# Cross-attention matmuls widened from 77 to 128 partitions: score weights, score output and the probability-value product

A Trainium2 kernel in raw Bass, reviewed for correctness before it was run.

## The reference

~~~python
import numpy as np
import jax
import jax.numpy as jnp
def _softmax(x, axis=-1):
    return jax.nn.softmax(x, axis=axis)
def _gelu(x):
    return jax.nn.gelu(x, approximate=True)
def _silu(x):
    return jax.nn.silu(x)
def _sigmoid(x):
    return jax.nn.sigmoid(x)
def _layernorm(x, axis=-1, eps=1e-05):
    m = jnp.mean(x, axis=axis, keepdims=True)
    v = jnp.var(x, axis=axis, keepdims=True)
    return (x - m) / jnp.sqrt(v + eps)
def _scatter_add(tgt, idx, src, axis=0):
    return tgt.at[idx].add(src)
def _segment_sum(src, seg, n):
    return jax.ops.segment_sum(src, seg, n)
kernel_name = 'mk_xattn_seq_d1_seqx_r4_59fe81'
def setup_inputs(seed: int=0):
    np.random.seed(seed)
    _w = jnp.asarray
    def _rec_inputs():
        import jax
        import jax.numpy as jnp
        _rk = jax.random.key(seed)
        x = -0.0002928 + 1 * jax.random.normal(jax.random.fold_in(_rk, 1), (2, 1024, 256), jnp.float32)
        _lenS = 1024 - jax.random.randint(jax.random.fold_in(_rk, 7), (2,), 0, max(1, 1024 // 4) + 1, jnp.int32)
        _lenS2 = 77 - jax.random.randint(jax.random.fold_in(_rk, 8), (2,), 0, max(1, 77 // 4) + 1, jnp.int32)
        _ctx_1024P = jax.random.normal(jax.random.fold_in(_rk, 11), (2, 16, 256), jnp.float32)
        _ctx_1024c = jax.random.dirichlet(jax.random.fold_in(_rk, 511), 0.3 * jnp.ones((16,), jnp.float32), (2, 77))
        _ctx_1024t = jnp.einsum('bsk,bkd->bsd', _ctx_1024c, _ctx_1024P)
        _ctx_1024t = _ctx_1024t * jax.lax.rsqrt(jnp.mean(jnp.square(_ctx_1024t)) + 1e-12) * 0.953939
        ctx_1024 = -1.39393e-06 + 0.999914 * (_ctx_1024t + 0.3 * jax.random.normal(jax.random.fold_in(_rk, 611), (2, 77, 256), jnp.float32))
        return (x, ctx_1024)
    x, ctx_1024 = _rec_inputs()
    def _L0_xattn_setup():
        import jax, jax.numpy as jnp
        import numpy as np
        B, T, TE, C, H = (2, 512, 512, 256, 16)
        DH = C // H
        EPS = 1e-05
        def _ln(x, g, b):
            mu = jnp.mean(x, axis=-1, keepdims=True)
            var = jnp.mean((x - mu) ** 2, axis=-1, keepdims=True)
            return (x - mu) * jax.lax.rsqrt(var + EPS) * g + b
        def _mha(xn, kv_src, Wq, bq, Wk, bk, Wv, bv, causal):
            q = jnp.einsum('btc,hcd->bhtd', xn, Wq) + bq[None, :, None, :]
            k = jnp.einsum('bsc,hcd->bhsd', kv_src, Wk) + bk[None, :, None, :]
            v = jnp.einsum('bsc,hcd->bhsd', kv_src, Wv) + bv[None, :, None, :]
            scale = DH ** (-0.5)
            scores = jnp.einsum('bhtd,bhsd->bhts', q, k) / scale
            if causal:
                Tq, Ts = (scores.shape[-2], scores.shape[-1])
                mask = jnp.tril(jnp.ones((Tq, Ts), dtype=bool))
                scores = jnp.where(mask[None, None], scores, -jnp.inf)
            attn = jax.nn.softmax(scores, axis=-1)
            out = jnp.einsum('bhts,bhsd->bhtd', attn, v)
            b_, h_, t_, d_ = out.shape
            return out.transpose(0, 2, 1, 3).reshape(b_, t_, h_ * d_)
        key = jax.random.key(seed)
        ks = jax.random.split(key, 24)
        s = 0.02
        d = {'x': jax.random.normal(ks[0], (B, T, C), jnp.float32), 'encoder_out': jax.random.normal(ks[1], (B, TE, C), jnp.float32), 'Wq_s': jax.random.normal(ks[2], (H, C, DH)) * s, 'bq_s': jnp.zeros((H, DH)), 'Wk_s': jax.random.normal(ks[3], (H, C, DH)) * s, 'bk_s': jnp.zeros((H, DH)), 'Wv_s': jax.random.normal(ks[4], (H, C, DH)) * s, 'bv_s': jnp.zeros((H, DH)), 'W1': jax.random.normal(ks[5], (C, C)) * s, 'b1': jnp.zeros((C,)), 'g1': jnp.ones((C,)), 'be1': jnp.zeros((C,)), 'Wq_c': jax.random.normal(ks[6], (H, C, DH)) * s, 'bq_c': jnp.zeros((H, DH)), 'Wk_c': jax.random.normal(ks[7], (H, C, DH)) * s, 'bk_c': jnp.zeros((H, DH)), 'Wv_c': jax.random.normal(ks[8], (H, C, DH)) * s, 'bv_c': jnp.zeros((H, DH)), 'W2': jax.random.normal(ks[9], (C, C)) * s, 'b2': jnp.zeros((C,)), 'g2': jnp.ones((C,)), 'be2': jnp.zeros((C,)), 'g3': jnp.ones((C,)), 'be3': jnp.zeros((C,)), 'Wf1': jax.random.normal(ks[10], (C, 4 * C)) * s, 'bf1': jnp.zeros((4 * C,)), 'Wf2': jax.random.normal(ks[11], (4 * C, C)) * s, 'bf2': jnp.zeros((C,))}
        return d
    _L0_xattn_all = _L0_xattn_setup()
    _L0_xattn_in = {k: v for k, v in _L0_xattn_all.items() if k in ('Wq_s', 'bq_s', 'Wk_s', 'bk_s', 'Wv_s', 'bv_s', 'W1', 'b1', 'g1', 'be1', 'Wq_c', 'bq_c', 'Wk_c', 'bk_c', 'Wv_c', 'bv_c', 'W2', 'b2', 'g2', 'be2', 'g3', 'be3', 'Wf1', 'bf1', 'Wf2', 'bf2')}
    del _L0_xattn_all
    return {'x': x, 'ctx_1024': ctx_1024, 'L0_xattn_Wq_s': _L0_xattn_in['Wq_s'], 'L0_xattn_bq_s': _L0_xattn_in['bq_s'], 'L0_xattn_Wk_s': _L0_xattn_in['Wk_s'], 'L0_xattn_bk_s': _L0_xattn_in['bk_s'], 'L0_xattn_Wv_s': _L0_xattn_in['Wv_s'], 'L0_xattn_bv_s': _L0_xattn_in['bv_s'], 'L0_xattn_W1': _L0_xattn_in['W1'], 'L0_xattn_b1': _L0_xattn_in['b1'], 'L0_xattn_g1': _L0_xattn_in['g1'], 'L0_xattn_be1': _L0_xattn_in['be1'], 'L0_xattn_Wq_c': _L0_xattn_in['Wq_c'], 'L0_xattn_bq_c': _L0_xattn_in['bq_c'], 'L0_xattn_Wk_c': _L0_xattn_in['Wk_c'], 'L0_xattn_bk_c': _L0_xattn_in['bk_c'], 'L0_xattn_Wv_c': _L0_xattn_in['Wv_c'], 'L0_xattn_bv_c': _L0_xattn_in['bv_c'], 'L0_xattn_W2': _L0_xattn_in['W2'], 'L0_xattn_b2': _L0_xattn_in['b2'], 'L0_xattn_g2': _L0_xattn_in['g2'], 'L0_xattn_be2': _L0_xattn_in['be2'], 'L0_xattn_g3': _L0_xattn_in['g3'], 'L0_xattn_be3': _L0_xattn_in['be3'], 'L0_xattn_Wf1': _L0_xattn_in['Wf1'], 'L0_xattn_bf1': _L0_xattn_in['bf1'], 'L0_xattn_Wf2': _L0_xattn_in['Wf2'], 'L0_xattn_bf2': _L0_xattn_in['bf2']}
def reference(x, ctx_1024, L0_xattn_Wq_s, L0_xattn_bq_s, L0_xattn_Wk_s, L0_xattn_bk_s, L0_xattn_Wv_s, L0_xattn_bv_s, L0_xattn_W1, L0_xattn_b1, L0_xattn_g1, L0_xattn_be1, L0_xattn_Wq_c, L0_xattn_bq_c, L0_xattn_Wk_c, L0_xattn_bk_c, L0_xattn_Wv_c, L0_xattn_bv_c, L0_xattn_W2, L0_xattn_b2, L0_xattn_g2, L0_xattn_be2, L0_xattn_g3, L0_xattn_be3, L0_xattn_Wf1, L0_xattn_bf1, L0_xattn_Wf2, L0_xattn_bf2):
    import jax
    import jax.numpy as jnp
    def _L0_xattn_ref(x, encoder_out, Wq_s, bq_s, Wk_s, bk_s, Wv_s, bv_s, W1, b1, g1, be1, Wq_c, bq_c, Wk_c, bk_c, Wv_c, bv_c, W2, b2, g2, be2, g3, be3, Wf1, bf1, Wf2, bf2):
        import jax, jax.numpy as jnp
        import numpy as np
        B, T, TE, C, H = (2, 512, 512, 256, 16)
        DH = C // H
        EPS = 1e-05
        def _ln(x, g, b):
            mu = jnp.mean(x, axis=-1, keepdims=True)
            var = jnp.mean((x - mu) ** 2, axis=-1, keepdims=True)
            return (x - mu) * jax.lax.rsqrt(var + EPS) * g + b
        def _mha(xn, kv_src, Wq, bq, Wk, bk, Wv, bv, causal):
            q = jnp.einsum('btc,hcd->bhtd', xn, Wq) + bq[None, :, None, :]
            k = jnp.einsum('bsc,hcd->bhsd', kv_src, Wk) + bk[None, :, None, :]
            v = jnp.einsum('bsc,hcd->bhsd', kv_src, Wv) + bv[None, :, None, :]
            scale = DH ** (-0.5)
            scores = jnp.einsum('bhtd,bhsd->bhts', q, k) / scale
            if causal:
                Tq, Ts = (scores.shape[-2], scores.shape[-1])
                mask = jnp.tril(jnp.ones((Tq, Ts), dtype=bool))
                scores = jnp.where(mask[None, None], scores, -jnp.inf)
            attn = jax.nn.softmax(scores, axis=-1)
            out = jnp.einsum('bhts,bhsd->bhtd', attn, v)
            b_, h_, t_, d_ = out.shape
            return out.transpose(0, 2, 1, 3).reshape(b_, t_, h_ * d_)
        xn1 = _ln(x, g1, be1)
        sa = _mha(xn1, xn1, Wq_s, bq_s, Wk_s, bk_s, Wv_s, bv_s, causal=True)
        x = x + (sa @ W1 + b1)
        xn2 = _ln(x, g2, be2)
        ca = _mha(xn2, encoder_out, Wq_c, bq_c, Wk_c, bk_c, Wv_c, bv_c, causal=False)
        x = x + (ca @ W2 + b2)
        xn3 = _ln(x, g3, be3)
        ff = jax.nn.relu(xn3 @ Wf1 + bf1) @ Wf2 + bf2
        return x + ff
    x = _L0_xattn_ref(x, ctx_1024, L0_xattn_Wq_s, L0_xattn_bq_s, L0_xattn_Wk_s, L0_xattn_bk_s, L0_xattn_Wv_s, L0_xattn_bv_s, L0_xattn_W1, L0_xattn_b1, L0_xattn_g1, L0_xattn_be1, L0_xattn_Wq_c, L0_xattn_bq_c, L0_xattn_Wk_c, L0_xattn_bk_c, L0_xattn_Wv_c, L0_xattn_bv_c, L0_xattn_W2, L0_xattn_b2, L0_xattn_g2, L0_xattn_be2, L0_xattn_g3, L0_xattn_be3, L0_xattn_Wf1, L0_xattn_bf1, L0_xattn_Wf2, L0_xattn_bf2)
    return x
_drawn_inputs = setup_inputs
def setup_inputs(seed=0):
    import zlib
    import numpy as np
    out = dict(_drawn_inputs(seed))
    spreads = {'L0_xattn_bq_s': (0.0, 0.8),
     'L0_xattn_bk_s': (0.0, 0.8),
     'L0_xattn_bv_s': (0.0, 0.1),
     'L0_xattn_b1': (0.0, 0.1),
     'L0_xattn_g1': (1.0, 0.6),
     'L0_xattn_be1': (0.0, 0.743),
     'L0_xattn_bq_c': (0.0, 0.41),
     'L0_xattn_bk_c': (0.0, 0.8),
     'L0_xattn_bv_c': (0.0, 0.273),
     'L0_xattn_b2': (0.0, 0.1),
     'L0_xattn_g2': (1.0, 0.6),
     'L0_xattn_be2': (0.0, 0.8),
     'L0_xattn_g3': (1.0, 0.555),
     'L0_xattn_be3': (0.0, 0.571),
     'L0_xattn_bf1': (0.0, 0.1),
     'L0_xattn_bf2': (0.0, 0.1)}
    factors = {}
    for name, (base, spread) in spreads.items():
        noise = np.random.default_rng([zlib.crc32(name.encode()), seed]).standard_normal(out[name].shape)
        drawn = base * np.exp(spread * noise) if base else spread * noise
        out[name] = jnp.asarray(drawn.astype(out[name].dtype))
    for name, factor in factors.items():
        out[name] = (out[name] * factor).astype(out[name].dtype)
    return out
~~~

## The kernel before

This version passed the check below.

Parts that the change does not touch are left out, as marked.

~~~python
from contextlib import ExitStack
import concourse.bass as bass
from concourse import mybir
ALU = mybir.AluOpType
ACT = mybir.ActivationFunctionType
AX = mybir.AxisListType
F32 = mybir.dt.float32
F32R = mybir.dt.float32r
BF16 = mybir.dt.bfloat16
P = 128
B, T, C, H, D = 2, 1024, 256, 16, 16
S_CTX = 77
FF = 4 * C
EPS = 1e-5
HI, LO = 0, 1
PASSES = [(HI, HI), (HI, LO), (LO, HI)]
KC = C // P
CHUNK = 512
CT = CHUNK // P
NCH = B * T // CHUNK
TILES = T // P
GH = 4
NG = B * H // GH
GW = GH * D
PARTS = 3
QP = [0, 0, 0, 1, 1, 2]
KP = [0, 1, 2, 0, 1, 0]
ROWS = D * len(QP)
Q_RUNS = [(0, 0, 3), (3, 1, 2), (5, 2, 1)]
K_RUNS = [(0, 0, 3), (3, 0, 2), (5, 0, 1)]
ROWS_S = ROWS + PARTS
SCALE = float(D) ** 0.5
NEG = -1e30
BANK = 512
M_BANKS = 3
S_BANKS = 3
P_SLOTS = 3
BQ_S, BK_S, BQ_C, BK_C, G1, BE1, G2, BE2, G3, BE3, BF1 = 0, 2, 4, 6, 8, 10, 12, 14, 16, 18, 20
NCOLS = 20 + FF // P
BV_S, B1, BV_C, B2, BF2 = range(5)
W1, WQ_C, W2 = 0, C, 2 * C
class Attention:
    def __init__(self, causal, keys, buffers, lead, gap, rows):
        self.causal, self.keys, self.nb = causal, keys, buffers
        self.kt = -(-keys // P)
# ... lines 46 to 135 left out
    def unit_width(self, u):
        ui, _, k = self.units[u]
        return min(BANK, self.steps[ui][1] - k * BANK)
    def unit_index(self, g, ui):
        return g * len(self.units) + self.first_unit(ui)
    def behind(self, what, g, u):
        lag, unit = self.moves[what]
        return g - lag if g >= lag and u == unit else None
    def left(self, what):
        return range(NG - self.moves[what][0], NG)
# ... lines 146 to 150 left out
SELF = Attention(True, T, buffers=3, lead=1.35, gap=0.12, rows=[(6.8, 6.9, 7.15), (7.3, 7.4, 7.6)])
CROSS = Attention(False, S_CTX, buffers=5, lead=2.3, gap=0.5, rows=[(7.05, 7.15, 7.55), (7.6, 7.7, 7.99)])
ACT_NORMS = [0, 1, 2, 3, 2 * NCH, 2 * NCH + 1]
SELF_EARLY = [14, 18, 22, 26, 30, 36, 44]
CROSS_EARLY = [12, 16]
# ... lines 156 to 158 left out
def build(nc, x, w_qkv, w_ctx, w_mid, w_f1, w_f2, ctx_t, cols, rows, out):
    x_d = x.rearrange("b t c -> (b t) c").rearrange("(n p) c -> p n c", p=P)
    out_d = out.rearrange("b t c -> (b t) c").rearrange("(n p) c -> p n c", p=P)
    q_dram = nc.dram_tensor("q_parts", (PARTS, NG, GW, T), BF16).ap()
    k_dram = nc.dram_tensor("k_parts", (PARTS, NG, GW, T), BF16).ap()
    qc_dram = nc.dram_tensor("qc_parts", (PARTS, NG, GW, T), BF16).ap()
    recip_dram = nc.dram_tensor("recip_rows", (2, NG // 2, 2 * GH, T), F32).ap()
    kc_dram = nc.dram_tensor("kc_parts", (PARTS, NG, GW, S_CTX), BF16).ap()
    with ExitStack() as ctx:
        def sb(name, shape, dt=F32):
            return ctx.enter_context(nc.sbuf_tensor(name, shape, dt))
        def sem(name):
            return ctx.enter_context(nc.semaphore(name))
# ... lines 172 to 181 left out
        recips = sb("recips", [P, T])
        sums = sb("sums", [P, 2 * GH * T // P])
        n_qkv, n_ctx = KC * 3 * C, KC * 2 * C
        wqkv = arena_h[:, 0:n_qkv].rearrange("p (k n) -> p k n", k=KC)
        wctx = arena_h[:, n_qkv:n_qkv + n_ctx].rearrange("p (k n) -> p k n", k=KC)
        ctxt = arena_h[:, n_qkv + n_ctx:n_qkv + n_ctx + KC * B * S_CTX].rearrange("p (k n) -> p k n", k=KC)
        with ExitStack() as self_only:
            arena_v = self_only.enter_context(nc.sbuf_tensor("arena_v", [P, NG * TILES * GW], F32))
        wf1_low = sb("wf1_low", [P, KC, FF], F32R)
        sb("wf2_place", [P, FF // P, C])
        v_self = arena_v[:, :].rearrange("p (g i c) -> p g i c", g=NG, i=TILES)
        wf1 = arena_v[:, 0:KC * FF].rearrange("p (k n) -> p k n", k=KC)
        wf2 = arena_v[:, KC * FF:2 * KC * FF].rearrange("p (k n) -> p k n", k=FF // P)
        v_ctx = sb("v_ctx", [S_CTX, NG, GW])
        wf1_high = sb("wf1_high", [P, KC, FF], F32R)
        wf1r = (wf1_high[:, :, :], wf1_low[:, :, :])
        v_group = sb("v_group", [P, 2, TILES, GH, 32])
        out_t = sb("out_t", [P, 2, T])
        max_a = sb("max_a", [P, 2, GH, TILES])
        max_b = sb("max_b", [P, 2, GH, 4])
        neg_m = sb("neg_m", [P, GH * TILES])
        neg_r = sb("neg_r", [P, GH * TILES])
        shift = sb("shift", [P, PARTS, GH * TILES], BF16)
        shift_t = sb("shift_t", [PARTS * GH * TILES, P], BF16)
        parts = sb("parts", [P, 4, PARTS, CHUNK], BF16)
        stats = sb("stats", [P, CT, 6])
        mean_var = sb("mean_var", [P, 2, CT, 2])
        veps = sb("veps", [P, 2, CT])
        rstd = sb("rstd", [P, 2, CT])
        neg_mean = sb("neg_mean", [P, 2, CT])
        xn = sb("xn", [P, 2, CT, C])
        with ExitStack() as attention_only:
            stacks = attention_only.enter_context(nc.sbuf_tensor("stacks", [ROWS_S, 6, GH, T], BF16))
            arena_p = attention_only.enter_context(nc.sbuf_tensor("arena_p", [P, P_SLOTS * GH * T], F32))
        q_stack = stacks[:, 0:5, :, :]
        k_self = stacks[:, 3:6, :, :]
        k_ctx = stacks[:, 5, :, :].rearrange("p h t -> p (h t)")[:, 0:NG * GH * S_CTX]\
            .rearrange("p (g h t) -> p g h t", g=NG, h=GH)
        probs = arena_p[:, :].rearrange("p (s h t) -> p s h t", s=P_SLOTS, h=GH)
        wf2r = sb("wf2r", [P, 2, FF // P, C], F32R)
        hid_r = sb("hid_r", [P, 2, FF // P, CHUNK], F32R)
        xn_r = sb("xn_r", [P, 2, 2, KC, CHUNK], F32R)
        sb("scratch_place", [P, 4 * 1024])
        wqkv_r = sb("wqkv_r", [P, 2, KC, 3 * C], F32R)
        at = [4 * 1024]
        def scratch(*shape):
            n = 1
            for s in shape:
                n *= s
            a = arena_p[:, at[0]:at[0] + n]
            at[0] += n
            names = "abcd"[:len(shape)]
            if len(shape) == 1:
                return a
            return a.rearrange("p (" + " ".join(names) + ") -> p " + " ".join(names),
                               **{k: s for k, s in zip(names, shape)})
        xn_t = scratch(2, KC, CHUNK)
        rest = scratch(4, CHUNK)
        full = rest[:, 0:2, :]
        ps = ctx.enter_context(nc.psum_tensor("ps", [P, 8, 512], F32))
        acc = ps[:, 6:8, :].rearrange("p b (j c) -> p (b j) c", c=C)
        out_region = ps[:, 6:8, :].rearrange("p b n -> p (b n)")
        def m_bank(use):
            return ps[:, S_BANKS + use % M_BANKS, :]
        x_in = [sem(f"x_in{n}") for n in range(NCH)]
        wqkv_in, col_in, row_in, ctx_in, mid_in, ff_in = (sem(n) for n in
            ("wqkv_in", "col_in", "row_in", "ctx_in", "mid_in", "ff_in"))
        consts = sem("consts")
        ln_stats, ln_var, ln_veps, ln_rstd, ln_done = (sem(n) for n in
            ("ln_stats", "ln_var", "ln_veps", "ln_rstd", "ln_done"))
        ln_neg, ln_pow = sem("ln_neg"), sem("ln_pow")
        bias_added = sem("bias_added")
        tp_full, tp_read = sem("tp_full"), sem("tp_read")
        ring_full = sem("ring_full")
        acc_full, acc_read = sem("acc_full"), sem("acc_read")
        split_a, split_v, split_b, split_p = (sem(n) for n in ("split_a", "split_v", "split_b", "split_p"))
        half_in = sem("half_in")
        parts_out = [sem(f"parts_out{s}") for s in range(4)]
# ... lines 260 to 264 left out
        class Sems:
            def __init__(self, pre, a):
# ... lines 267 to 269 left out
                self.shift_in = [s(f"shift_in{p}") for p in range(a.nb)]
                self.v_set = s("v_set")
                self.max_full, self.max_read = s("max_full"), s("max_read")
                self.maxima = s("maxima")
# ... lines 274 to 290 left out
        U_KC, U_QC, U_H = 4 * NCH, 4 * NCH + 2, 4 * NCH + 2 + 2 * NCH
        def split_unit(u):
            if u < U_KC:
                n, s = divmod(u, 4)
                dst, c0 = (k_dram, BK_S) if s % 2 else (q_dram, BQ_S)
                hh = s // 2
            elif u < U_QC:
                hh = u - U_KC
                d = [kc_dram[:, 4 * b + 2 * hh:4 * b + 2 * hh + 2, :, :] for b in range(B)]
                return B * S_CTX, BK_C + hh, [(a.rearrange("p g r t -> (g r) p t"), b * S_CTX, S_CTX)
                                              for b, a in enumerate(d)]
            else:
                n, hh = divmod(u - U_QC, 2)
                dst, c0 = qc_dram, BQ_C
            b, t0 = n // 2, (n % 2) * CHUNK
            a = dst[:, 4 * b + 2 * hh:4 * b + 2 * hh + 2, :, t0:t0 + CHUNK]
            return CHUNK, c0 + hh, [(a.rearrange("p g r t -> (g r) p t"), 0, CHUNK)]
        def parts_landed(u):
            return 16 * sum(2 if U_KC <= v < U_QC else 1 for v in range(u % 4, u + 1, 4))
        def unit_bank(u):
            if u < U_KC:
# ... lines 312 to 328 left out
        def _(sp):
# ... lines 330 to 340 left out
            def store_parts(u):
                width, _, dsts = split_unit(u)
                sp.wait_ge(split_p, u + 1)
                for dst, c0, w in dsts:
                    sp.dma_start(dst, parts[:, u % 4, :, c0:c0 + w]).then_inc(parts_out[u % 4], 16)
            def load_blocks(src, dst, which, gs, arrived, lo=0, hi=None, blks=range(len(QP))):
                for blk in blks:
                    r0, n = next((b * D + blk - b, n) for b, _, n in Q_RUNS if b <= blk < b + n)
# ... lines 349 to 351 left out
            def load_half(half):
                lo, hi = half * CHUNK, (half + 1) * CHUNK
                arrived = S1.q_in[0] if half else half_in
                for slot in range(2):
                    sp.wait_ge(parts_out[slot], parts_landed(4 * half + slot))
                load_blocks(q_dram, q_stack[:, 0, :, :], QP, slice(0, 1), arrived, lo, hi)
                load_blocks(k_dram, k_self[:, 0, :, :], KP, slice(0, 1), arrived, lo, hi)
# ... lines 359 to 362 left out
            def load_stacks(a, s, g, runs=range(2 * len(Q_RUNS))):
                par = g % a.nb
                at_least(sp, s.scores, len(a.units) * (g - a.nb + 1))
                for n in runs:
# ... lines 367 to 369 left out
                    elif a.causal:
                        load_run(k_dram, k_self[0:ROWS, par, :, :], g, s.q_in[par], *K_RUNS[n - len(Q_RUNS)], False)
            def attention(a, s, lo, hi=None):
                def load_shift(g):
                    sp.wait_ge(s.max_read, a.use_at["shift", g] + 1)
# ... lines 375 to 394 left out
                for op, *what in a.pe[lo:hi]:
# ... lines 396 to 404 left out
                    if a.causal and op == "score" and what[0] == NG - 1 and a.step_end(*what) == 1:
                        sp.wait_ge(S1.v_set, NG)
                        sp.dma_start(wf1, w_f1.rearrange("(k p) n -> p k n", p=P)).then_inc(ff_in, 16)
                        sp.dma_start(wf2, w_f2.rearrange("(k p) n -> p k n", p=P)).then_inc(ff_in, 16)
                    if op == "score" and what[0] and what[1] in a.load_at:
# ... lines 410 to 412 left out
                        if a.causal and what[0] == NG - 2:
                            sp.wait_ge(S1.scores, len(a.units) * (NG - 2))
                            load_blocks(kc_dram, k_ctx.rearrange("p g h t -> p (g h) t"), KP, slice(0, NG), S2.k_in,
                                        blks=[blk])
                if hi is None:
                    if not a.causal:
                        pack_sums(sp, a, s, NG - 2)
# ... lines 420 to 426 left out
            def wait_parts(units):
                for slot in range(4):
                    sp.wait_ge(parts_out[slot], parts_landed(max(u for u in range(units) if u % 4 == slot)))
            for u in range(U_QC):
                if u in (NCH, 2 * NCH):
                    load_half(u // NCH - 1)
# ... lines 433 to 436 left out
            load_stacks(SELF, S1, 2)
            wait_parts(U_QC)
            attention(SELF, S1, 0)
            for n in range(NCH):
                if n == NCH - 1:
                    attention(CROSS, S2, 0, CROSS_EARLY[-1])
                store_parts(U_QC + 2 * n)
                store_parts(U_QC + 2 * n + 1)
                if n == 1:
                    wait_parts(U_QC + NCH)
                if n >= 1 and n < NCH - 1:
                    load_stacks(CROSS, S2, 2 * n - 2)
# ... lines 449 to 459 left out
        def _(pool):
            c = [0]
            def made(ins, n=1):
                ins.then_inc(consts, 1)
                c[0] += 1
            made(pool.memset(identf[:, :], 0.0))
# ... lines 466 to 483 left out
                    .then_inc(ln_pow if k in ACT_NORMS else ln_rstd, 1)
                if k in ACT_NORMS:
                    pool.wait_ge(ln_pow, ACT_NORMS.index(k) + 1)
                    pool.wait_ge(ln_neg, ACT_NORMS.index(k) + 1)
                    pool.tensor_tensor(neg_mean[:, k % 2, :], neg_mean[:, k % 2, :], rstd[:, k % 2, :], ALU.mult)\
                        .then_inc(ln_rstd, 1)
            def add_bias(k):
                n = k % NCH
                r = (B1, B2, BF2)[k // NCH]
                pool.wait_ge(ln_done, CT * (k + 1))
                if k == 0:
                    pool.wait_ge(row_in, 16)
                for j in range(CT):
                    xt = xs[:, n * CT + j, :]
                    ins = pool.tensor_tensor(xt, xt, row[:, r, :], ALU.add)
                ins.then_inc(bias_added, 1)
            def third_parts(*units):
                for u in units:
                    width, _, _ = split_unit(u)
                    p = parts[:, u % 4, :, 0:width]
                    pool.wait_ge(split_b, u + 1)
                    pool.tensor_tensor(p[:, 2, :], rest[:, u % 4, 0:width], p[:, 1, :], ALU.subtract)\
                        .then_inc(split_p, 1)
            def weight_halves(high, low, w, done):
                pool.tensor_copy(high, w).then_inc(done, 1)
                pool.wait_ge(done, 1)
                pool.tensor_tensor(low, w, high, ALU.subtract).then_inc(done, 1)
            def attention(a, s, lo=0, hi=None):
                def set_v(g):
                    pool.wait_ge(acc_read, 2 * a_at["v", 1 + 2 * (g // (NG // B))] + 2 if a.causal
                                 else 2 * a_at["vc", 0] + 2)
                    if a.causal:
                        at_least(pool, s.pv, a.n_pieces * (g - 1))
                        src = v_self[:, g, :, :].rearrange("p i (h d) -> p i h d", d=D)
                        dst = v_group[:, g % 2, :, :, 0::2]
                    else:
                        src = v_ctx[:, :, :].rearrange("p g (h d) -> p g h d", d=D)
                        dst = v_group[0:S_CTX, 0, :, :, 0::2]
                    pool.tensor_copy(dst, src).then_inc(s.v_set, 1)
                def split_shift(g):
                    pool.wait_ge(s.maxima, g + 1)
                    m = max_a[:, g % 2, :, :].rearrange("p h i -> p (h i)")
                    base = 5 * g
                    pool.tensor_scalar(neg_m[:, :], m, -1.0, None, ALU.mult).then_inc(s.shift_step, 1)
                    pool.wait_ge(s.shift_step, base + 1)
                    pool.tensor_copy(shift[:, 0, :], neg_m[:, :]).then_inc(s.shift_step, 1)
                    pool.wait_ge(s.shift_step, base + 2)
                    pool.tensor_tensor(neg_r[:, :], neg_m[:, :], shift[:, 0, :], ALU.subtract)\
                        .then_inc(s.shift_step, 1)
                    pool.wait_ge(s.shift_step, base + 3)
                    pool.tensor_copy(shift[:, 1, :], neg_r[:, :]).then_inc(s.shift_step, 1)
                    pool.wait_ge(s.shift_step, base + 4)
                    pool.tensor_tensor(shift[:, 2, :], neg_r[:, :], shift[:, 1, :], ALU.subtract)\
                        .then_inc(s.shift_step, 1)
                def mask(g, ui):
                    pool.wait_ge(s.exps, a.unit_index(g, ui + 1))
                    for i, q0, w, off in a.steps[ui][0]:
                        blk = probs[:, a.probs_slot(g, ui), :, off:off + P]
                        pool.affine_select(out=blk, in_=blk, compare_op=ALU.is_ge, fill=0.0, base=0,
                                           pattern=[[0, GH], [1, P]], channel_multiplier=-1).then_inc(s.masked, 1)
                if lo == 0:
                    set_v(0)
                for op, *what in a.pe[lo:hi]:
                    if op == "m" and a.uses[what[0]] == ("chunk", a.uses[what[0]][1], len(a.chunks) - 1):
                        g = a.uses[what[0]][1]
                        split_shift(g)
                        if not a.causal and g in (NG - 5, NG - 4):
                            add_bias(NCH + 2 + g - (NG - 5))
                        if not a.causal and g == NG - 1:
                            pool.wait_ge(ff_in, 32)
                            weight_halves(*wf1r, wf1, wf1_halves)
                    if op == "norm":
                        ln_root((NCH if a.causal else 2 * NCH) + what[0])
                    if op == "score" and a.causal and a.step_end(*what) is not None:
                        mask(what[0], a.step_end(*what))
                        if a.step_end(*what) == 0 and what[0] + 1 < NG:
                            set_v(what[0] + 1)
            made(pool.memset(v_group[:, :, :, :, 1::2], 1.0))
            def low_half(k):
                for kc in range(KC):
# ... lines 564 to 581 left out
            pool.wait_ge(bias_added, NCH)
            made(pool.memset(k_self[ROWS:ROWS_S, :, :, :], 1.0))
            pool.wait_ge(consts, 9)
            third_parts(*range(12, U_QC))
            attention(SELF, S1)
            add_bias(NCH)
            add_bias(NCH + 1)
            third_parts(*range(U_QC, U_QC + 4))
            ln_root(NCH + 2)
            ln_root(NCH + 3)
            third_parts(U_QC + 4, U_QC + 5)
            attention(CROSS, S2, 0, CROSS_EARLY[1])
            third_parts(U_QC + 6, U_QC + 7)
            attention(CROSS, S2, CROSS_EARLY[1])
            pool.wait_ge(S2.pv, CROSS.n_pieces * NG)
# ... lines 597 to 604 left out
        def _(act):
            def copy_norm(k):
                i, p = k, k % 2
                gcol, bcol = ((G1, BE1), (G2, BE2), (G3, BE3))[k // NCH]
                for kc in range(KC):
# ... lines 610 to 612 left out
                    if kc == 0 and NCH + 2 <= k < 2 * NCH:
                        act.wait_ge(ring_full, U_QC + 2 * (k - NCH - 2) + 2)
                    if kc == 0 and 2 * NCH + 2 <= k:
                        act.wait_ge(ring_full, U_H + 8 * (k - 2 * NCH - 2) + 8)
# ... lines 617 to 619 left out
                    if k >= 2 * NCH or k < NCH:
                        nc.scalar.activation(xn_r[:, HI, p, kc, :], ps[:, kc, :], ACT.Identity,
                                             scale=col[:, gcol + kc:gcol + kc + 1],
                                             bias=col[:, bcol + kc:bcol + kc + 1]).then_inc(xn_full, 1)
                    nc.scalar.activation(xn_t[:, p, kc, :], ps[:, kc, :], ACT.Identity,
                                         scale=col[:, gcol + kc:gcol + kc + 1],
                                         bias=col[:, bcol + kc:bcol + kc + 1]).then_inc(tp_read, 1)
            def first_part(u):
                width, c, _ = split_unit(u)
                act.wait_ge(ring_full, u + 1)
                if u >= 4:
                    act.wait_ge(parts_out[u % 4], parts_landed(u - 4))
                nc.scalar.activation(parts[:, u % 4, 0, 0:width], ps[:, unit_bank(u), 0:width], ACT.Identity,
                                     bias=col[:, c:c + 1]).then_inc(split_a, 1)
            def second_part(u):
# ... lines 635 to 644 left out
            def attention(a, s):
                def exp(g, u):
                    ui, h, k = a.units[u]
                    unit, width = len(a.units) * g + u, a.unit_width(u)
                    if u == 0 or a.units[u - 1][0] != ui:
                        step = a.n_steps * g + ui
                        if step >= P_SLOTS:
                            act.wait_ge(s.pv, a.pieces_to(step - P_SLOTS))
                    act.wait_ge(s.scores, unit + 1)
                    nc.scalar.activation(probs[0:a.kp, a.probs_slot(g, ui), h, k * BANK:k * BANK + width],
                                         ps[0:a.kp, unit % S_BANKS, 0:width], ACT.Exp, scale=SCALE)\
# ... lines 656 to 698 left out
            split(range(4 * (NCH - 1), U_QC))
            act.wait_ge(split_p, U_QC)
            act.wait_ge(acc_full, 2 * a_at["vc", 0] + 2)
            act.wait_ge(tp_full, 2 * NCH)
# ... lines 703 to 705 left out
            for n in range(NCH):
                if n >= 2:
                    copy_norm(NCH + n)
                split(range(U_QC + 2 * n, U_QC + 2 * n + 2))
            act.wait_ge(split_p, U_H)
            act.wait_ge(ring_full, U_H)
            attention(CROSS, S2)
# ... lines 713 to 729 left out
        def _(pe):
            def turn_norm(k):
                i, p = k, k % 2
                pe.wait_ge(ln_done, CT * (k + 1))
                for kc in range(KC):
                    at_least(pe, tp_read, 2 * (i - 1) + kc + 1)
                    for j in range(CT):
                        ins = nc.tensor.transpose(ps[:, kc, j * P:(j + 1) * P], xn[:, p, j, kc * P:(kc + 1) * P],
                                                  identf[:, :])
                    ins.then_inc(tp_full, 1)
            def ring_free(u):
                if u < U_KC:
# ... lines 742 to 744 left out
                    elif c == 3 or c == 0 and n:
                        pe.wait_ge(split_v, (u - 3 if c else u - 1) + 1)
                elif u < U_QC:
                    if u == U_KC:
                        pe.wait_ge(split_v, U_KC)
                    else:
                        pe.wait_ge(acc_read, 2 * a_at["v", NCH - 1] + 1)
                elif u < U_H:
                    n, hh = divmod(u - U_QC, 2)
                    if hh and n >= 2:
                        pe.wait_ge(acc_read, 2 * a_at["w", 2 * NCH - 1] + 1)
# ... lines 756 to 759 left out
            def project(u, k, weights, rhs, width, n_terms=KC):
                ring_free(u)
                for t in range(n_terms):
                    ins = nc.tensor.matmul(ps[:, unit_bank(u), 0:width], weights(t), rhs(t),
                                           start=(t == 0), stop=(t == n_terms - 1))
                ins.then_inc(ring_full, 1)
            def rows_product(key, lhs_t, rhs, n_k):
                i = a_at[key]
                for half in range(2):
# ... lines 769 to 771 left out
                    if half == 0 and key == ("w", NCH + 2):
                        pe.wait_ge(split_v, U_QC + 4)
                    for j in (2 * half, 2 * half + 1):
                        for k in range(n_k):
                            ins = nc.tensor.matmul(acc[:, j, :], lhs_t(k, j), rhs(k), start=(k == 0),
                                                   stop=(k == n_k - 1))
                    ins.then_inc(acc_full, 1)
            def qkv(n):
                p = n % 2
# ... lines 781 to 794 left out
            def context():
                pe.wait_ge(ctx_in, 32)
                for hh in range(2):
                    project(U_KC + hh, 0, lambda kc: wctx[:, kc, hh * P:(hh + 1) * P], lambda kc: ctxt[:, kc, :],
                            B * S_CTX)
                i = a_at["vc", 0]
                pe.wait_ge(acc_read, 2 * i)
                pe.wait_ge(split_v, U_QC)
                for b in range(B):
                    for kc in range(KC):
                        ins = nc.tensor.matmul(acc[0:S_CTX, 2 * b, :], ctxt[:, kc, b * S_CTX:(b + 1) * S_CTX],
                                               wctx[:, kc, C:2 * C], start=(kc == 0), stop=(kc == KC - 1))
                    ins.then_inc(acc_full, 1)
            def attention(a, s, lo, hi=None):
                def k_rows(n, g, h, lo, hi):
                    return (k_self[0:n, g % a.nb, h, lo:hi] if a.causal else k_ctx[0:n, g, h, lo:hi])
                def chunk(use, g, c):
                    t, h0, nh, s0, w = a.chunks[c]
# ... lines 813 to 819 left out
                        if g == 0 and not a.causal:
                            pe.wait_ge(s.k_in, 16 * len(KP))
                    diagonal = a.causal and s0 + w == (t + 1) * P
                    for h in range(h0, h0 + nh):
                        o = (h - h0) * w
                        ins = nc.tensor.matmul(m_bank(use)[:, o:o + w],
                                               q_stack[0:ROWS, g % a.nb, h, t * P:(t + 1) * P],
                                               k_rows(ROWS, g, h, s0, s0 + w), start=True, stop=not diagonal)
                        if diagonal:
                            ins = nc.tensor.matmul(m_bank(use)[:, o + w - P:o + w], identb[:, :], maskb[:, :],
                                                   start=False, stop=True)
                    return ins
                def shift_rows(use, g):
                    pe.wait_ge(s.shift_step, 5 * (g + 1))
                    dst = m_bank(use).bitcast(BF16)[0:PARTS * GH * TILES, 0:P]
                    return nc.tensor.transpose(dst, shift[:, :, :].rearrange("p a b -> p (a b)"), identb[:, :])
                def rows(use, n, half):
                    pe.wait_ge(s.heads_done, KC)
                    if a.causal and n == 0:
                        pe.wait_ge(mid_in, 16)
                    w0 = W1 if a.causal else W2
                    for j in range(2):
                        t0 = n * CHUNK + (2 * half + j) * P
                        for kc in range(KC):
                            ins = nc.tensor.matmul(m_bank(use)[:, j * C:(j + 1) * C], heads_out[:, kc, t0:t0 + P],
                                                   wmid[:, kc, w0:w0 + C], start=(kc == 0), stop=(kc == KC - 1))
                    return ins
                def score(g, u):
                    ui, h, k = a.units[u]
                    unit = len(a.units) * g + u
                    if u == 0:
                        pe.wait_ge(s.shift_in[g % a.nb], 16 * PARTS * (g // a.nb + 1))
                    at_least(pe, s.exps, unit - S_BANKS + 1)
                    for i, q0, w, off in a.steps[ui][0]:
                        lo, hi = max(off, k * BANK), min(off + w, (k + 1) * BANK)
                        if lo < hi:
                            keys = min(P, a.keys - i * P)
                            ins = nc.tensor.matmul(ps[0:keys, unit % S_BANKS, lo - k * BANK:hi - k * BANK],
                                                   k_rows(ROWS_S, g, h, i * P, i * P + keys),
                                                   q_stack[:, g % a.nb, h, q0 + lo - off:q0 + hi - off],
                                                   start=True, stop=True)
                    ins.then_inc(s.scores, 1)
                def product(g, n):
                    ui, parts_of = a.pieces[n]
                    tiles = a.steps[ui][0]
                    if a.causal:
                        masked = [tiles[m][0] for m, bank in parts_of if tiles[m][1] // BANK == bank]
                        pe.wait_ge(s.exps, a.unit_index(g, ui + 1))
                        if masked:
                            pe.wait_ge(s.masked, a.kt * g + masked[-1] + 1)
                    else:
                        pe.wait_ge(s.exps, len(a.units) * g + GH * (n + 1))
                    if ui == 0:
                        pe.wait_ge(s.v_set, g + 1 if a.causal else 1)
                        at_least(pe, s.out_copied, g if a.causal else a.n_copies * (g - 1) + n + 1)
                    slot = a.probs_slot(g, ui)
                    for m, bank in parts_of:
                        i, q0, w, off = tiles[m]
                        lo, hi = max(q0, BANK * bank), BANK * (bank + 1)
                        last = i == a.kt - 1 or a.causal and bank == 0 and i == 3
                        for h in range(GH):
                            v = v_group[0:a.kp, g % 2, i, h, :] if a.causal else v_group[0:a.kp, 0, g, h, :]
                            o = off + lo - q0
                            ins = nc.tensor.matmul(out_region[32 * h:32 * h + 32, lo:hi], v,
                                                   probs[0:a.kp, slot, h, o:o + hi - lo],
                                                   start=(i == 0), stop=last, skip_group_check=True)
                    ins.then_inc(s.pv, 1)
                for op, *what in a.pe[lo:hi]:
                    if op == "score":
                        score(*what)
                    elif op == "product":
                        product(*what)
                    elif op == "m":
                        use = what[0]
                        kind, *of = a.uses[use]
                        at_least(pe, s.max_read, use - M_BANKS + 1)
                        {"chunk": chunk, "shift": shift_rows, "rows": rows}[kind](use, *of)\
                            .then_inc(s.max_full, 1)
            pe.wait_ge(consts, 7)
            for k in range(NCH):
                turn_norm(k)
                if k:
                    qkv(k - 1)
            attention(SELF, S1, SELF.late_chunk, SELF_EARLY[0])
            qkv(NCH - 1)
            attention(SELF, S1, SELF_EARLY[4], SELF_EARLY[5])
            context()
            attention(SELF, S1, SELF_EARLY[5], SELF_EARLY[6])
            pe.wait_ge(split_v, U_QC)
            pe.wait_ge(acc_read, 2 * a_at["vc", 0] + 2)
            pe.wait_ge(consts, 9)
            attention(SELF, S1, SELF_EARLY[6])
            pe.wait_ge(S1.max_read, len(SELF.uses))
            pe.wait_ge(S1.exps, NG * len(SELF.units))
            def heads_product(k, s, w0):
                b, t0 = k % NCH // 2, k % 2 * CHUNK
                pe.wait_ge(s.heads_done, KC * (b + 1))
                rows_product(("w", k), lambda kc, j: heads_out[:, KC * b + kc, t0 + j * P:t0 + (j + 1) * P],
                             lambda kc: wmid[:, kc, w0:w0 + C], KC)
            def qc(n):
                k = NCH + n
                pe.wait_ge(tp_read, 2 * k + 2)
                for hh in range(2):
                    project(U_QC + 2 * n + hh, k, lambda kc: wmid[:, kc, WQ_C + hh * P:WQ_C + (hh + 1) * P],
                            lambda kc: xn_t[:, k % 2, kc, :], CHUNK)
            turn_norm(NCH)
# ... lines 926 to 952 left out
            def hidden(n):
                k = 2 * NCH + n
                pe.wait_ge(xn_low, KC * (n + 1))
                for f in range(FF // P):
# ... lines 957 to 959 left out
                    for i, (kc, hw, hx) in enumerate(terms):
                        ins = nc.tensor.matmul(ps[:, 2 + u % 4, :], wf1r[hw][:, kc, f * P:(f + 1) * P],
                                               xn_r[:, hx, k % 2, kc, :], start=(i == 0),
                                               stop=(i == len(terms) - 1))
                    ins.then_inc(ring_full, 1)
            for n in range(NCH):
                hidden(n)
# ... lines 967 to 972 left out
        def _(dve):
            def ln_sums(k):
# ... lines 975 to 980 left out
                for j in range(CT):
                    ins = nc.vector.bn_aggr(mean_var[:, p, j, :], stats[:, j, :])
                ins.then_inc(ln_var, 1)
            def ln_apply(k):
                n, p = k % NCH, k % 2
# ... lines 986 to 991 left out
            def split(u):
                width, c, _ = split_unit(u)
                dve.wait_ge(split_a, u + 1)
                at_least(dve, split_p, u - 3)
                nc.vector.scalar_tensor_tensor(rest[:, u % 4, 0:width], ps[:, unit_bank(u), 0:width],
                                               col[:, c:c + 1], parts[:, u % 4, 0, 0:width], ALU.add, ALU.subtract)\
                    .then_inc(split_v, 1)
            def add_v(n):
                b, i0 = n // 2, (n % 2) * CT
                for half in range(2):
                    dve.wait_ge(acc_full, 2 * a_at["v", n] + half + 1)
                    for j in (2 * half, 2 * half + 1):
                        dst = v_self[:, 4 * b:4 * b + 4, i0 + j, :]
                        ins = nc.vector.tensor_tensor(dst, acc[:, j, :].rearrange("p (g c) -> p g c", g=4),
                                                      row[:, BV_S, :].rearrange("p (g c) -> p g c", g=4), ALU.add)
                    ins.then_inc(acc_read, 1)
            def add_half(bank, n, half):
                xt = xs[:, n * CT + 2 * half:n * CT + 2 * half + 2, :]
                return nc.vector.tensor_tensor(xt, bank, xt, ALU.add)
            def add_rows(key, n, bias_k):
# ... lines 1012 to 1016 left out
                dve.wait_ge(acc_read, 2 * i + 2)
            def attention(a, s, lo, hi=None):
                def chunk(use, g, c):
                    t, h0, nh, s0, w = a.chunks[c]
# ... lines 1021 to 1150 left out
def kernel(x, ctx_1024, **w):
# ... lines 1152 to 1177 left out
    args = [nc.dram_tensor(f"in_{k}", v.shape, mybir.dt.from_np(v.dtype), kind="ExternalInput").ap()
            for k, v in arrays.items()]
    out = nc.dram_tensor("out", (B, T, C), F32, kind="ExternalOutput").ap()
# ... lines 1181 to 1184 left out
~~~

## The change

The cross-attention has 77 context keys, so its score matmul loaded 77 stationary columns and its product contracted over 77 partitions. The change gives both matmuls the full 128. The score reads 128 columns of the packed context-key row, running on into the next head's keys, and the product contracts over all partitions of `probs` and `v_group`. The value rows past key 76 are set to zero, together with their ones columns, so the extra partitions add nothing to the output or the row sums.

~~~diff
--- before.py
+++ after.py
@@ -214,10 +214,10 @@
             stacks = attention_only.enter_context(nc.sbuf_tensor("stacks", [ROWS_S, 6, GH, T], BF16))
             arena_p = attention_only.enter_context(nc.sbuf_tensor("arena_p", [P, P_SLOTS * GH * T], F32))
         q_stack = stacks[:, 0:5, :, :]
         k_self = stacks[:, 3:6, :, :]
-        k_ctx = stacks[:, 5, :, :].rearrange("p h t -> p (h t)")[:, 0:NG * GH * S_CTX]\
-            .rearrange("p (g h t) -> p g h t", g=NG, h=GH)
+        k_ctx_row = stacks[:, 5, :, :].rearrange("p h t -> p (h t)")
+        k_ctx = k_ctx_row[:, 0:NG * GH * S_CTX].rearrange("p (g h t) -> p g h t", g=NG, h=GH)
         probs = arena_p[:, :].rearrange("p (s h t) -> p s h t", s=P_SLOTS, h=GH)
         wf2r = sb("wf2r", [P, 2, FF // P, C], F32R)
         hid_r = sb("hid_r", [P, 2, FF // P, CHUNK], F32R)
         xn_r = sb("xn_r", [P, 2, 2, KC, CHUNK], F32R)
@@ -516,8 +516,12 @@
                         at_least(pool, s.pv, a.n_pieces * (g - 1))
                         src = v_self[:, g, :, :].rearrange("p i (h d) -> p i h d", d=D)
                         dst = v_group[:, g % 2, :, :, 0::2]
                     else:
+                        pool.wait_ge(split_p, U_QC + 6)
+                        pool.memset(v_group[64:P, 0, :, :, :], 0.0).then_inc(s.v_set, 1)
+                        pool.wait_ge(s.v_set, 1)
+                        pool.memset(v_group[0:S_CTX, 0, :, :, 1::2], 1.0).then_inc(s.v_set, 1)
                         src = v_ctx[:, :, :].rearrange("p g (h d) -> p g h d", d=D)
                         dst = v_group[0:S_CTX, 0, :, :, 0::2]
                     pool.tensor_copy(dst, src).then_inc(s.v_set, 1)
                 def split_shift(g):
@@ -852,11 +856,12 @@
                     at_least(pe, s.exps, unit - S_BANKS + 1)
                     for i, q0, w, off in a.steps[ui][0]:
                         lo, hi = max(off, k * BANK), min(off + w, (k + 1) * BANK)
                         if lo < hi:
-                            keys = min(P, a.keys - i * P)
-                            ins = nc.tensor.matmul(ps[0:keys, unit % S_BANKS, lo - k * BANK:hi - k * BANK],
-                                                   k_rows(ROWS_S, g, h, i * P, i * P + keys),
+                            at = (g * GH + h) * S_CTX
+                            ins = nc.tensor.matmul(ps[:, unit % S_BANKS, lo - k * BANK:hi - k * BANK],
+                                                   k_rows(ROWS_S, g, h, i * P, (i + 1) * P) if a.causal
+                                                   else k_ctx_row[0:ROWS_S, at:at + P],
                                                    q_stack[:, g % a.nb, h, q0 + lo - off:q0 + hi - off],
                                                    start=True, stop=True)
                     ins.then_inc(s.scores, 1)
                 def product(g, n):
@@ -869,20 +874,20 @@
                             pe.wait_ge(s.masked, a.kt * g + masked[-1] + 1)
                     else:
                         pe.wait_ge(s.exps, len(a.units) * g + GH * (n + 1))
                     if ui == 0:
-                        pe.wait_ge(s.v_set, g + 1 if a.causal else 1)
+                        pe.wait_ge(s.v_set, g + 1 if a.causal else 3)
                         at_least(pe, s.out_copied, g if a.causal else a.n_copies * (g - 1) + n + 1)
                     slot = a.probs_slot(g, ui)
                     for m, bank in parts_of:
                         i, q0, w, off = tiles[m]
                         lo, hi = max(q0, BANK * bank), BANK * (bank + 1)
                         last = i == a.kt - 1 or a.causal and bank == 0 and i == 3
                         for h in range(GH):
-                            v = v_group[0:a.kp, g % 2, i, h, :] if a.causal else v_group[0:a.kp, 0, g, h, :]
+                            v = v_group[0:a.kp, g % 2, i, h, :] if a.causal else v_group[:, 0, g, h, :]
                             o = off + lo - q0
                             ins = nc.tensor.matmul(out_region[32 * h:32 * h + 32, lo:hi], v,
-                                                   probs[0:a.kp, slot, h, o:o + hi - lo],
+                                                   probs[:, slot, h, o:o + hi - lo],
                                                    start=(i == 0), stop=last, skip_group_check=True)
                     ins.then_inc(s.pv, 1)
                 for op, *what in a.pe[lo:hi]:
                     if op == "score":
~~~

## The check

The check is the build for the chip, then a run in the instruction-level simulator with its race detector on. The run must end, and the outputs must be finite and agree with the reference within bounds. The ways it can end:

A. it passes
B. a data race: two accesses to the same memory (SBUF, PSUM or DRAM) that nothing orders, a PSUM bank conflict among them
C. a semaphore race: a wait that different increments can meet, or an increment or clear that is not ordered with a wait and can change what the wait sees
D. deadlock or hang: instructions wait on each other for ever, whether the build finds the cycle, the simulator stops, or the run times out
E. NaN or inf turns up in an output or on the way
F. wrong values: finite, but they differ from the reference by more than the check allows
G. a read of memory that was never written or still holds another tile's data, or an access out of bounds
H. the build refuses the kernel: no space, an operand or instruction that the hardware rules do not allow, or a check of the builder such as low-precision accumulation
I. the chip stops the program with an error

## The review, before the run

**Score operand.** `at = (g * GH + h) * S_CTX` is at most 31·77 = 2387, so the slice ends at 2515 of 4096 columns and stays in bounds. Columns up to 2463 come from the `kc_dram` loads, which PE awaits through `s.k_in`. Columns 2464..2515 hold self-attention keys of group 5 (slot 5 is `k_self` parity 2, head 2). PE already waited for those, and rows 96..98 were set to 1.0. The values are finite and ordered.

**Score output.** `ps[:, unit % S_BANKS, ...]` now writes partitions 77..127 too. `at_least(pe, s.exps, unit - S_BANKS + 1)` still guards each bank. Earlier full-height users of these banks already had to be ordered against rows 0..76. The exponential still reads `ps[0:a.kp]`, and the old operand pairing implies `kp` = 77, so the extra score rows are never consumed.

**`v_group`.** Pool is the only writer. `third_parts(U_QC + 4, U_QC + 5)` precedes the call, so `split_p` does reach `U_QC + 6` and the wait cannot hang. That unit also follows the self-attention products through PE's program order and `ring_full`, which protects the old readers. The zero memset covers rows 64..127. `pool.wait_ge(s.v_set, 1)` orders it before the ones and the copy, which rewrite rows 64..76. Those last two touch disjoint odd and even columns.

**`v_set` counts.** There are three increments, `set_v(0)` runs once for cross (`if lo == 0`), and PE waits for 3. `S2.v_set` is separate from `S1.v_set`.

**`probs` rows 77..127 (least trust).** The product now reads `probs[:, slot, h, o:o + hi - lo]`, but the cross exponential writes only `probs[0:a.kp, ...]`. Nothing in the change initialises the other 51 rows. A zero weight cancels only finite data, because 0·NaN is NaN. Every byte of the three slots must therefore have been written earlier.

- The self-attention tiles are 1024, 896, 768, 640, 512, 384, 256 and 128 wide.
- The wait `a.kt * g + masked[-1] + 1` needs tiles in ascending order. The `if lo < hi` test implies that tiles of one step can lie in different banks.
- Consecutive packing into 1024 columns gives six steps: 0, 1, 2, 3, then either {4,5},{6,7} or {4},{5,6,7}.
- `step >= P_SLOTS` with `step = a.n_steps * g + ui` implies slots rotate modulo 3. Six is a multiple of three, so step `ui` always uses slot `ui % 3`.
- Slot 0 receives step 0, all 1024 columns, so it is complete.
- Slot 1 receives at most 896 columns, but `xn_t` and `rest` are views of exactly that slot (4096 floats from offset 4096) and fill it.
- Slot 2 receives steps 2 and 5, at most 768 columns. The aliased `wqkv_r` is 2·2·768 = 3072 floats, which covers heads 0..2 only.

The aliased tensors total 4096+8192+4096+4096+3072 = 23552 floats, against 24576 for `stacks` plus `arena_p`. The missing 1024 floats are head 3 of slot 2. Its columns 768..1023 therefore have no visible writer in rows 77..127.

Cross has one step per group, so one of its first three groups uses slot 2. Its product over query bank 1 with `h` = 3 streams those bytes. Unwritten memory is NaN in the simulator, so if the read goes through, `out_region[96:128, 768:1024]` becomes NaN and carries into the normalised heads and the output. Slots 0 and 1 are complete, so the first bad product comes at the first group that uses slot 2.

The step table and slot function are in omitted lines. A seven-step or eight-step schedule would rotate full-width steps through every slot and leave only finite residue, in which case the kernel would pass. Zeroing those probability rows once, or exponentiating all 128 rows, would remove the doubt.

**Other checks.** The stale rows are ordered for PE: `act.wait_ge(split_p, U_H)` precedes the cross exponentials and PE waits on those. Finite residue cancels exactly, so wrong finite values are unlikely. The partition starts of 0 and 64 are legal.

Chances: A 16, B 5, C 2, D 2, E 46, F 2, G 25, H 2, I 0.

Forecast: E

## The result

The version read memory that it had not written, or went out of bounds.

~~~text
RuntimeError: Attempt to read data for sbuf tensor arena_p (id: 38) accessed memory that's potentially conflicting with
  - wqkv_r (line 169, 
~~~

## The repair

A later version passed the same check. Against the failing version:

~~~diff
--- before.py
+++ after.py
@@ -581,18 +581,22 @@
             third_parts(*range(4, 8))
             low_half(3)
             add_bias(2)
             third_parts(*range(8, 12))
             add_bias(3)
             pool.wait_ge(bias_added, NCH)
             made(pool.memset(k_self[ROWS:ROWS_S, :, :, :], 1.0))
             pool.wait_ge(consts, 9)
             third_parts(*range(12, U_QC))
+            pool.wait_ge(acc_full, 2 * a_at["v", NCH - 1] + 2)
+            pool.wait_ge(split_p, U_QC)
+            made(pool.memset(probs[64:P, 2, :, SELF.steps[2][1]:T], 0.0))
+            pool.wait_ge(consts, 10)
             attention(SELF, S1)
             add_bias(NCH)
             add_bias(NCH + 1)
             third_parts(*range(U_QC, U_QC + 4))
             ln_root(NCH + 2)
             ln_root(NCH + 3)
             third_parts(U_QC + 4, U_QC + 5)
             attention(CROSS, S2, 0, CROSS_EARLY[1])
             third_parts(U_QC + 6, U_QC + 7)
~~~

## Why

**The fault.** The change widens the moving operand of the product from `probs[0:a.kp, slot, h, o:o + hi - lo]` to `probs[:, slot, h, o:o + hi - lo]`. For cross-attention the exponential still writes only `probs[0:a.kp, a.probs_slot(g, ui), h, ...]`, so rows 77..127 are read as something earlier code left there. The zeroed rows of `v_group` make the arithmetic result zero for finite data. They do not make the read legal.

**Whose bytes they are.** `probs` is a view of `arena_p`. `stacks` and `arena_p` are opened under `attention_only`, which closes before `wf2r`, `hid_r`, `xn_r`, `scratch_place` and `wqkv_r` are placed over the same space. Counting floats per partition:

- `wf2r` and `hid_r` take 4096 + 8192 = 12288, the size of `stacks`.
- `xn_r` takes 4096, slot 0 of `arena_p`.
- `scratch_place` takes 4096, slot 1.
- `wqkv_r` takes 2·2·768 = 3072, heads 0..2 of slot 2.

This agrees with the message, which names `arena_p` as read and `wqkv_r` as a conflicting tensor. By line count, its "line 169" is the `sbuf_tensor` call inside `sb`.

Self-attention writes all 128 rows of a slot, but only as many columns as its steps need. Slot 0 gets a full-width step. In slot 1 the leftover columns were written through `xn_t` and `rest`, which are slices of `arena_p` itself and so belong to it. In heads 0..2 of slot 2 the columns past the width of step 2 were last written as `wqkv_r`.

If that width is 768 and cross slots rotate by group, the order is as follows. The bank 0 of the first group in slot 2 reads columns 0..511, which are covered. Bank 1 reads 512..1023, and in `for h in range(GH)` head 0 already meets `wqkv_r` bytes. The run would be refused there, before head 3.

**The repair.** One line removes the fault: `made(pool.memset(probs[64:P, 2, :, SELF.steps[2][1]:T], 0.0))`. It writes the leftover columns of slot 2, all four heads, in the name of `arena_p`. Its start at 64 also clears rows 64..76, which the cross exponentials rewrite before use. Its columns begin where step 2 ends, and nothing is added for slots 0 and 1. That confirms which slot was short.

The other lines order this write:

- `pool.wait_ge(acc_full, 2 * a_at["v", NCH - 1] + 2)` and `pool.wait_ge(split_p, U_QC)` hold it until the last value product and the query and key projections are done. Those should be the last readers of `wqkv_r`; the lines of `qkv` that read it are left out.
- `pool.wait_ge(consts, 10)` makes Pool see the memset finished before it goes on. Pool later raises `S2.v_set`, and PE's wait for 3 then covers the memset.

No line of the hunk is unrelated. This cures the fault: the leftover bytes of slot 2 are now defined zeros.

**Not settled.** The message is cut off and does not print the reading instruction. The step table and `probs_slot` are left out, so 768 and the rotation by group are inferred. Head 3 of slot 2 has no printed writer for its last columns. Whether it would have given NaN was not run, because the run ended first and the repair clears it as well.

## On a chip

For heads 0..2 only the checker objects: the stale bytes are parts of finite weights, and the zero rows of `v_group` cancel them. Head 3 of slot 2 has no printed writer for its leftover columns, so a NaN or inf pattern there would spoil the output through a zero weight. This rests on the code and the arithmetic; nothing shown says what those bytes hold on a chip.

## The review in hindsight

The review named the right operand, the right slot and the right columns, and its first proposed cure, zeroing those rows once, is what the repair does. It chose E with G second, so the place was found and the letter was wrong.

One step that went wrong is "The aliased `wqkv_r` is 2·2·768 = 3072 floats, which covers heads 0..2 only." It was guided by "Every byte of the three slots must therefore have been written earlier." Bytes written under another tensor's name were counted as covered, so only head 3 seemed dangerous. The code showed the difference: `xn_t` and `rest` come from `arena_p[:, at[0]:at[0] + n]`, while `wqkv_r` is its own `sb("wqkv_r", ...)`. Bytes of the second kind still belong to another tensor, and the loop over `h` reaches head 0 before head 3.

A second flaw is "or exponentiating all 128 rows, would remove the doubt". Rows past 76 score another head's keys, while `chunk` scores only the head's own keys for the maximum. Those exponentials are not bounded by it and could overflow (not run).

## What to carry to other kernels

When a matmul is widened to more partitions with zero weights on the new rows, list who last wrote every new row and column of the other operand, for each buffer slot, and whether those values are finite. Where tensors share space, ask not only whether the byte was written but under which tensor: this run refused bytes of `arena_p` last written as `wqkv_r`. With slots filled to different widths, check every slot whose widest write falls short of the full width. Clear a remainder that has no such writer, ordered after the last use of the old tensor and before the first new read.
